# A change to a kernel

A Trainium2 kernel in raw Bass. Each change is traced through the code before it is run; then its result is given, and at the end why.

## The inputs

From the reference program:

~~~python
kernel_name = 'mk_adaln_d1_jaxref_r8_52db2d'
~~~

The reference program's inputs, by name, type and shape:

~~~text
L0_attn_x: float32 [8, 1024, 128]
L0_attn_Wq: float32 [128, 128]
L0_attn_Wk: float32 [128, 128]
L0_attn_Wv: float32 [128, 128]
L0_attn_Wbeta: float32 [128, 16]
L0_attn_b_beta: float32 [16]
L0_attn_Wo: float32 [128, 128]
L0_attn_b_o: float32 [128]
L0_attn_ln_g: float32 [128]
L0_attn_ln_b: float32 [128]
L0_ffn_ln_gamma: float32 [128]
L0_ffn_ln_beta: float32 [128]
L0_ffn_gate_w: float32 [8, 128]
L0_ffn_w1: float32 [8, 256, 128]
L0_ffn_w2: float32 [8, 128, 256]
L0_c: float32 [8, 128]
L0_wmod: float32 [128, 768]
~~~

## The kernel

This version passes the check below. Parts that the changes do not touch are left out, as marked.

~~~python
from contextlib import ExitStack
import concourse.bass as bass
from concourse import mybir
F32 = mybir.dt.float32
F32R = mybir.dt.float32r
U32 = mybir.dt.uint32
ALU = mybir.AluOpType
ACT = mybir.ActivationFunctionType
AX_X = mybir.AxisListType.X
P = 128
TILES = 4
TOK = TILES * P
# ... lines 13 to 15 left out
SPLIT = (0, 1, 3)
class Group:
# ... lines 18 to 24 left out
    def slot(self):
# ... lines 26 to 32 left out
def exists(group):
    return not isinstance(group.b, int) or group.number >= 0
def nth(group, per, n):
    return (2 * per) * group.b + (per * group.k + n)
def turn(group, by=16):
    return by * group.b + by * (group.k // 2 + 1)
def adaln_moe_kernel(nc, x, cT, wmod, wq, wk, wv, wbeta, b_beta, wo, vectors, gateT,
                     w1T, w2T, out):
    GROUPS = x.shape[0]
    BATCHES = cT.shape[1]
    HEADS = wbeta.shape[1]
    D = P // HEADS
    E = gateT.shape[1]
    assert GROUPS == 2 * BATCHES and E == 8
    with ExitStack() as ctx:
        def sb(name, shape, dt=F32):
            return ctx.enter_context(nc.sbuf_tensor(name, shape, dt))
        def psum(name, shape):
            return ctx.enter_context(nc.psum_tensor(name, shape, F32))
        def sem(name):
            return ctx.enter_context(nc.semaphore(name))
        up_ps = psum("up_ps", [P, 3, TOK])
        down_ps = psum("down_ps", [P, 2, TOK])
# ... lines 56 to 71 stand in the diff
        Q, K, V, BETA, OUT = range(5)
        wq_sb = sb("wq_sb", [P, P])
        wv_sb = sb("wv_sb", [P, P])
        wbeta_sb = sb("wbeta_sb", [P, HEADS])
        head_sums = sb("head_sums", [P, 2, HEADS])
        cols = sb("cols", [P, 6])
        half_b_beta = sb("half_b_beta", [P, 1])
# ... lines 79 to 94 left out
        scale_h = sb("scale_h", [P, BATCHES])
        rows = sb("rows", [P, BATCHES, 4, P])
        SCALE_A, SHIFT_A, SCALE_B, SHIFT_B = range(4)
        x_tm = sb("x_tm", [P, 2, TOK])
        ln1_bn = sb("ln1_bn", [P, TILES, 6])
        ln1_mv = sb("ln1_mv", [P, TILES, 2])
        ln1_ve = sb("ln1_ve", [P, TILES])
        ln1_r = sb("ln1_r", [P, TILES])
        ln1_neg = sb("ln1_neg", [P, TILES])
        ln1_nmr = sb("ln1_nmr", [P, TILES])
        n1_tm = sb("n1_tm", [P, TOK])
        h_cm = sb("h_cm", [P, TOK])
        h_hi = sb("h_hi", [P, TOK], F32R)
        h_lo = sb("h_lo", [P, TOK], F32R)
        beta_tanh = sb("beta_tanh", [P, TOK])
        beta_cm = sb("beta_cm", [P, TOK])
        vsum_cm = sb("vsum_cm", [P, TOK])
        kv_cm = sb("kv_cm", [P, TOK])
        state_cm = sb("state_cm", [P, 2, TOK])
        o_cm = sb("o_cm", [P, TOK])
        o_hi = sb("o_hi", [P, TOK], F32R)
        o_lo = sb("o_lo", [P, TOK], F32R)
        z_cm = sb("z_cm", [P, TOK])
        xb_tm = sb("xb_tm", [P, 2, TOK])
        lnz_bn = sb("lnz_bn", [P, TILES, 6])
# ... lines 120 to 125 stand in the diff
        ln2_bn = sb("ln2_bn", [P, TILES, 6])
# ... lines 127 to 132 stand in the diff
        ln3_bn = sb("ln3_bn", [P, TILES, 6])
        ln3_mv = sb("ln3_mv", [P, TILES, 2])
        ln3_ve = sb("ln3_ve", [P, TILES])
        ln3_r = sb("ln3_r", [P, TILES])
        raw_logits = sb("raw_logits", [P, TILES, E])
        scaled_logits = sb("scaled_logits", [P, TILES, E])
# ... lines 139 to 165 left out
        s_weights = {n: sem("loaded_" + n) for n in
                     ("c", "wmod", "wq", "wk", "wv", "wbeta", "wo", "cols", "gate", "w1", "w2")}
# ... lines 168 to 171 left out
        consts = sem("consts")
# ... lines 173 to 176 left out
        mod_cols_done = sem("mod_cols_done")
# ... lines 178 to 183 left out
        gate_split = sem("gate_split")
# ... lines 185 to 187 left out
        w2_hi_done = sem("w2_hi_done")
        w1_split = sem("w1_split")
        w2_split = sem("w2_split")
# ... lines 191 to 193 left out
        ln1_r_done = sem("ln1_r_done")
        ln1_neg_done = sem("ln1_neg_done")
        ln1_nmr_done = sem("ln1_nmr_done")
        n1_done = sem("n1_done")
        n1_turned = sem("n1_turned")
# ... lines 199 to 201 left out
        beta_ps_done = sem("beta_ps_done")
        v_ps_done = sem("v_ps_done")
        k_ps_done = sem("k_ps_done")
        q_ps_done = sem("q_ps_done")
        beta_tanh_done = sem("beta_tanh_done")
        vsum_done = sem("vsum_done")
        beta_done = sem("beta_done")
        kv_done = sem("kv_done")
        scan_done = sem("scan_done")
        o_done = sem("o_done")
        o_hi_done = sem("o_hi_done")
        o_lo_done = sem("o_lo_done")
        out_ps_done = sem("out_ps_done")
        z_done = sem("z_done")
        xb_done = sem("xb_done")
        z_turned = sem("z_turned")
        lnz_bn_done = sem("lnz_bn_done")
# ... lines 219 to 224 stand in the diff
        ln2_bn_done = sem("ln2_bn_done")
# ... lines 226 to 231 stand in the diff
        ln3_bn_done = sem("ln3_bn_done")
        ln3_mv_done = sem("ln3_mv_done")
        ln3_ve_done = sem("ln3_ve_done")
        ln3_r_done = sem("ln3_r_done")
        logits_ps_done = sem("logits_ps_done")
        logits_read = sem("logits_read")
# ... lines 238 to 254 left out
        comb_em_done = sem("comb_em_done")
        comb_spread = sem("comb_spread")
        h2_turned = sem("h2_turned")
# ... lines 258 to 268 left out
        out_done = sem("out_done")
        block = ctx.enter_context(nc.Block())
        def run(engine, slot):
            def step(experts, late, early):
                for s in range(E):
                    slot(s, experts, late, early)
# ... lines 275 to 286 left out
        def tile(t):
            return slice(t * P, (t + 1) * P)
        def tiles_of(rows):
            return lambda t: rows[:, tile(t)]
# ... lines 291 to 296 left out
        split_before = [sum(e < n for e in SPLIT) for n in range(E + 1)]
        NS = len(SPLIT)
        def first_of_all(g):
            return isinstance(g.b, int) and g.number == 0
        def has_next(g):
            return not (isinstance(g.b, int) and g.number + 1 >= GROUPS)
# ... lines 303 to 310 left out
        def batch_col(cols_of_batches, g):
            batch = g.batch
            return cols_of_batches[:, batch:batch + 1] if isinstance(batch, int) \
                else cols_of_batches[:, bass.ds(batch, 1)]
        def x2_of(g, first=0, width=TOK):
            start = (g.batch % 2) * (2 * TOK) + (g.slot * TOK + first)
            return x2_tm[:, start:start + width] if isinstance(start, int) else x2_tm[:, bass.ds(start, width)]
        def settle(engine):
            engine.nop(nofuse=True)
# ... lines 320 to 323 left out
        def gb_of(g):
            return batch_col(gates[:, 1, :], g)
        @block.sync
        def _(sp):
            def load_x(g):
                if exists(g - 2):
                    sp.wait_ge(n1_done, nth(g - 2, 1, 1))
                    settle(sp)
                    sp.wait_ge(xb_done, nth(g - 2, 1, 1))
                settle(sp)
                sp.dma_start(x_tm[:, g.slot, :], x[g.number]).then_inc(x_loaded[g.slot], 16)
# ... lines 335 to 344 left out
            sp.dma_start(w2[:], w2T).then_inc(s_weights["w2"], 16)
            def slot(s, experts, late, early):
                if s == 1 and early and has_next(early) and not first_of_all(early):
                    load_x(early + 1)
                if s == 0 and experts:
                    sp.wait_ge(comb_em_done, nth(experts, 1, 1))
                    settle(sp)
                    if exists(experts - 1):
                        sp.wait_ge(comb_spread, nth(experts - 1, E, E))
                        settle(sp)
# ... lines 355 to 357 left out
            def store(g):
                sp.wait_ge(out_done, nth(g, 1, 1))
                settle(sp)
                sp.dma_start(out[g.number], out_tm[:, g.slot, :]).then_inc(stored[g.slot], 16)
            run(sp, slot)
# ... lines 363 to 366 left out
        def _(pool):
            nc.gpsimd.memset(ident[:], 0.0).then_inc(ident_zero, 1)
            pool.wait_ge(ident_zero, 1)
            nc.gpsimd.affine_select(out=ident[:], in_=ident[:], compare_op=ALU.not_equal, fill=1.0, base=0,
                                    pattern=[[-1, P]], channel_multiplier=1).then_inc(consts, 1)
            nc.gpsimd.memset(minus_half[:], -0.5).then_inc(consts, 1)
# ... lines 373 to 379 stand in the diff
                nc.gpsimd.tensor_scalar(ve[:], mv[:, :, 1], 1.0, EPS, ALU.mult, ALU.add).then_inc(ve_done, 1)
                pool.wait_ge(ve_done, nth(g, 1, 1))
# ... lines 382 to 395 stand in the diff
                if e >= 4:
                    pool.wait_ge(scaled_done, nth(g, E, e - 3))
                elif exists(g - 1):
                    pool.wait_ge(scaled_done, nth(g - 1, E, e + 5))
                settle(pool)
                nc.gpsimd.partition_broadcast(comb_cm[:, e % 4, :], comb_row[0:1, e * TOK:(e + 1) * TOK], P)\
                    .then_inc(comb_spread, 1)
            def add_expert(g, e):
                pool.wait_ge(scaled_done, nth(g, E, e + 1))
                if e >= 2:
                    pool.wait_ge(sum_done, nth(g, E - 1, e - 1))
                nc.gpsimd.tensor_tensor(sum_cm[:, g.slot, :], sum_cm[:, g.slot, :], scaled_cm[:, e % 2, :], ALU.add)\
                    .then_inc(sum_done, 1)
            def slot(s, experts, late, early):
                if experts and s == 0 and exists(experts - 1):
                    add_expert(experts - 1, E - 1)
# ... lines 412 to 419 stand in the diff
                        pool.wait_ge(q_ps_done, nth(early - 1, 1, 1))
                    nc.gpsimd.tensor_tensor(h_lo[:], h_cm[:], h_hi[:].bitcast(F32), ALU.subtract)\
                        .then_inc(h_lo_done, 1)
                if experts:
                    if s == 0:
                        spread(experts, 0)
                    elif s == 1:
                        spread(experts, 1)
                        spread(experts, 2)
                    elif s < 7:
                        spread(experts, s + 1)
                    if s >= 2:
                        add_expert(experts, s - 1)
# ... lines 433 to 438 stand in the diff
                        elif first_of_all(early - 2):
                            pool.wait_ge(rows_done, BATCHES)
                        if exists(early - 2):
                            pool.wait_ge(x2_done, nth(early - 2, 1, 1))
# ... lines 443 to 450 stand in the diff
        @block.scalar
        def _(act):
            act.dma_start(cols[:, 1:6], vectors).then_inc(s_weights["cols"], 16)
# ... lines 454 to 460 stand in the diff
            def first_norm(g):
# ... lines 462 to 471 stand in the diff
                    act.wait_ge(up_done, nth(g, CHUNKS, c + 1))
                    if f == 0:
                        if e >= 2:
                            act.wait_ge(down_done, nth(g, E, e - 1))
                        elif exists(g - 1):
                            act.wait_ge(down_done, nth(g - 1, E, e + 7))
                    if e in SPLIT:
# ... lines 479 to 482 left out
            def gate_sum(g):
# ... lines 484 to 486 left out
                settle(act)
                nc.scalar.activation(gated_cm[:], sum_cm[:, g.slot, :], ACT.Copy, scale=gb_of(g))\
                    .then_inc(gated_done, 1)
            def copy_rows(b):
                act.wait_ge(rows_ps_done, b + 1)
                nc.scalar.activation(rows[:, b].rearrange("p w c -> p (w c)"), row_bank(b), ACT.Copy)\
                    .then_inc(rows_done, 1)
            def slot(s, experts, late, early):
                if late and first_of_all(late) and s < BATCHES - 1:
# ... lines 496 to 504 left out
                if experts and s == 0:
                    act.wait_ge(comb_turned, nth(experts, 1, 1))
                    if exists(experts - 1):
                        act.wait_ge(row_loaded, nth(experts - 1, 16, 16))
                    nc.scalar.activation(comb_em[:], ps2[0:E * TILES, 0:P], ACT.Copy).then_inc(comb_em_done, 1)
                if experts and s < 7:
# ... lines 511 to 517 stand in the diff
                if early:
                    if s == 0:
                        act.wait_ge(n1_turned, nth(early, 1, 1))
                        if first_of_all(early):
                            act.wait_ge(mod_cols_done, 1)
# ... lines 523 to 529 stand in the diff
                            act.wait_ge(q_ps_done, nth(early - 1, 1, 1))
                        nc.scalar.activation(h_hi[:], h_cm[:], ACT.Copy).then_inc(h_hi_done, 1)
                        if first_of_all(early):
# ... lines 533 to 538 stand in the diff
                        if exists(early - 1):
# ... lines 540 to 552 stand in the diff
                            act.wait_ge(out_ps_done, nth(early - 1, 1, 1))
                        nc.scalar.activation(o_hi[:], o_cm[:], ACT.Copy).then_inc(o_hi_done, 1)
                        if first_of_all(early):
                            copy_rows(0)
                if late:
                    if s == 4:
                        act.wait_ge(h2_turned, nth(late, 1, 1))
                        if exists(late - 2):
                            act.wait_ge(up_done, nth(late - 2, CHUNKS, CHUNKS))
                        nc.scalar.activation(h2_hi[:, late.slot, :], ps2[:], ACT.Copy).then_inc(h2_hi_done, 1)
                    if s == 6:
# ... lines 564 to 566 left out
                        nc.scalar.activation(exp_tanh[:], below[:], ACT.Tanh, scale=0.5 / 2 ** EXP_SQUARINGS)\
                            .then_inc(exp_tanh_done, 1)
            first_norm(Group(0, 0))
            run(act, slot)
            gate_sum(Group(BATCHES - 1, 1))
        @block.vector
        def _(dve):
            done = [0]
            def then(ins):
                done[0] += 1
                ins.then_inc(setup_step, 1)
                dve.wait_ge(setup_step, done[0])
            def first_stats(g):
                dve.wait_ge(x_loaded[g.slot], turn(g))
                stats(g, tiles_of(x_tm[:, g.slot, :]), ln1_bn, ln1_bn_done, ln1_mv, ln1_mv_done, ln1_nmr_done)
            def stats(g, src, bn, bn_done, mv, mv_done, mv_used):
                settle(dve)
                for t in range(TILES):
                    ins = nc.vector.bn_stats(bn[:, t, :], src(t))
                ins.then_inc(bn_done, 1)
                dve.wait_ge(bn_done, nth(g, 1, 1))
                if exists(g - 1):
                    dve.wait_ge(mv_used, nth(g - 1, 1, 1))
                settle(dve)
                for t in range(TILES):
                    ins = nc.vector.bn_aggr(mv[:, t, :], bn[:, t, :])
                ins.then_inc(mv_done, 1)
            first_stats(Group(0, 0))
            dve.wait_ge(silu_tanh_done, 1)
            then(nc.vector.tensor_scalar(c_sig[:], c_tanh[:], 0.5, 0.5, ALU.mult, ALU.add))
            nc.vector.tensor_tensor(silu_c[:], c_sb[:], c_sig[:], ALU.mult).then_inc(silu_done, 1)
            dve.wait_ge(s_weights["cols"], 32)
            nc.vector.tensor_scalar(half_b_beta[:], cols[:, 0:1], 0.5, None, ALU.mult).then_inc(half_b_beta_done, 1)
# ... lines 600 to 604 left out
            nc.vector.tensor_copy(by_head(attn_w[:, BETA, :]), repeated(wbeta_sb[:]))
            dve.wait_ge(s_weights["wv"], 16)
            nc.vector.tensor_reduce(head_sums[:, 0, :], by_head(wv_sb[:]), AX_X, ALU.add)
            dve.wait_ge(mods_ps_done, 1)
            nc.vector.tensor_copy(mods[:, 0, :], ps0[:, 0:BATCHES])
            nc.vector.tensor_scalar(scale_h[:], ps0[:, BATCHES:2 * BATCHES], 1.0, None, ALU.add)\
                .then_inc(mod_cols_done, 1)
            dve.wait_ge(s_weights["wq"], 16)
            then(nc.vector.tensor_reduce(head_sums[:, 1, :], by_head(wq_sb[:]), AX_X, ALU.add))
            nc.vector.tensor_copy(by_head(attn_w[:, V, :]), repeated(head_sums[:, 0, :]))
# ... lines 615 to 618 left out
            nc.vector.tensor_tensor(attn_lo[:], attn_w[:], attn_hi[:].bitcast(F32), ALU.subtract)\
                .then_inc(attn_split, 1)
            dve.wait_ge(mods_ps_done, 2)
            then(nc.vector.tensor_copy(mods[:, 2:].rearrange("p j b -> p (j b)"), ps2[:, 2 * BATCHES:6 * BATCHES]))
            gagb = mods[:, 2:6:3, :]
            then(nc.vector.tensor_scalar(sign[:], gagb, 0.0, 2.0, ALU.is_ge, ALU.mult))
            then(nc.vector.tensor_scalar(sign[:], sign[:], -1.0, None, ALU.add))
            then(nc.vector.tensor_tensor(size[:], gagb, sign[:], ALU.mult))
            nc.vector.scalar_tensor_tensor(out=gates[:], in0=size[:], scalar=GATE_FLOOR, in1=sign[:],
                                           op0=ALU.max, op1=ALU.mult).then_inc(gates_done, 1)
            nc.vector.tensor_scalar(row_cols[:, :, SCALE_B], mods[:, 4, :], 1.0, None, ALU.add)
            nc.vector.tensor_copy(row_cols[:, :, SHIFT_B], mods[:, 3, :])
            dve.wait_ge(gates_done, 1)
            nc.vector.tensor_scalar(row_cols[:, :, SCALE_A], gates[:, 0, :], cols[:, 4:5], None, ALU.mult)
            nc.vector.tensor_scalar(row_cols[:, :, SHIFT_A], gates[:, 0, :], cols[:, 5:6], None, ALU.mult)\
# ... lines 634 to 645 stand in the diff
                if e == 0:
                    if exists(g - 2):
                        dve.wait_ge(gated_done, nth(g - 2, 1, 1))
                    dst = sum_cm[:, g.slot, :]
                else:
                    if e >= 3:
# ... lines 652 to 654 left out
                    dst = scaled_cm[:, e % 2, :]
                nc.vector.tensor_tensor(dst, down_ps[:, e % 2, :], comb_cm[:, e % 4, :], ALU.mult)\
                    .then_inc(scaled_done, 1)
            def gelu_low(g, e):
                dve.wait_ge(gelu_done, nth(g, CHUNKS, 2 * e + 2))
                dve.wait_ge(gelu_hi_done, nth(g, 2 * NS, 2 * split_before[e] + 2))
                nc.vector.tensor_tensor(gelu_lo[:, e % 2], gelu_cm[:, e % 2], gelu_hi[:, e % 2].bitcast(F32),
                                        ALU.subtract).then_inc(gelu_lo_done, 1)
            def add_residual(g):
                dve.wait_ge(gated_turned, nth(g, 1, 1))
                if exists(g - 2):
                    dve.wait_ge(stored[g.slot], turn(g - 2))
                nc.vector.tensor_tensor(out_tm[:, g.slot, :], ps0[:], x2_of(g), ALU.add)\
# ... lines 668 to 678 stand in the diff
                    dve.wait_ge(beta_done, nth(early, 1, 1))
                    dve.wait_ge(kv_done, nth(early, 1, 1))
                    if exists(early - 2):
                        dve.wait_ge(o_done, nth(early - 2, 1, 1))
                    start = 0.0 if early.slot == 0 else state_cm[:, 0, TOK - 1:TOK]
                    nc.vector.tensor_tensor_scan(state_cm[:, early.slot, :], beta_cm[:], kv_cm[:], start,
                                                 ALU.mult, ALU.add).then_inc(scan_done, 1)
                    dve.wait_ge(scan_done, nth(early, 1, 1))
# ... lines 687 to 689 left out
                    nc.vector.tensor_tensor(o_cm[:], ps0[:], state_cm[:, early.slot, :], ALU.mult)\
                        .then_inc(o_done, 1)
                if s == 5:
                    dve.wait_ge(o_hi_done, nth(early, 1, 1))
                    nc.vector.tensor_tensor(o_lo[:], o_cm[:], o_hi[:].bitcast(F32), ALU.subtract)\
                        .then_inc(o_lo_done, 1)
                if s == 2 and first_of_all(early):
# ... lines 697 to 723 stand in the diff
                        dve.wait_ge(rows_done, 1)
                    elif first_of_all(late - 1):
                        dve.wait_ge(rows_done, BATCHES)
                    nc.vector.tensor_tensor(by_tile(nza_tm[:]), by_tile(nz_tm[:]), row_of(SCALE_A, late, TILES),
                                            ALU.mult).then_inc(nza_done, 1)
                    dve.wait_ge(nza_done, nth(late, 1, 1))
                    dve.wait_ge(xb_done, nth(late, 1, 1))
                    nc.vector.tensor_tensor(x2_of(late), nza_tm[:], xb_tm[:, late.slot, :], ALU.add)\
# ... lines 732 to 741 stand in the diff
                    dve.wait_ge(n2c_done, nth(late, 1, 1))
                    if exists(late - 1):
                        dve.wait_ge(h2_turned, nth(late - 1, 1, 1))
                    nc.vector.tensor_tensor(by_tile(h2_tm[:]), by_tile(n2c_tm[:]), row_of(SHIFT_B, late, TILES),
                                            ALU.add).then_inc(h2_done, 1)
                    dve.wait_ge(h2_done, nth(late, 1, 1))
                    stats(late, tiles_of(h2_tm), ln3_bn, ln3_bn_done, ln3_mv, ln3_mv_done, ln3_ve_done)
                if s == 6:
                    dve.wait_ge(logits_ps_done, nth(late, 1, 1))
                    dve.wait_ge(ln3_r_done, nth(late, 1, 1))
                    nc.vector.tensor_reduce(raw_logits[:], ps2[:, 0:2 * TILES * E]
                                            .rearrange("p (t w e) -> p t e w", w=2, e=E), AX_X, ALU.add)\
                        .then_inc(logits_read, 1)
                    dve.wait_ge(logits_read, nth(late, 1, 1))
                    nc.vector.tensor_tensor(scaled_logits[:], raw_logits[:],
                                            ln3_r[:].rearrange("p (t o) -> p t o", o=1).broadcast_to([P, TILES, E]),
                                            ALU.mult).then_inc(logits_scaled, 1)
                    dve.wait_ge(logits_scaled, nth(late, 1, 1))
                    nc.vector.tensor_tensor(logits[:], scaled_logits[:],
                                            gate_bias[:].rearrange("p (o e) -> p o e", o=1)
                                            .broadcast_to([P, TILES, E]), ALU.add).then_inc(logits_done, 1)
                    dve.wait_ge(logits_done, nth(late, 1, 1))
                    settle(dve)
                    for t in range(TILES):
                        ins = nc.vector.max(top[:, t, :], logits[:, t, :])
                    ins.then_inc(top_done, 1)
                    dve.wait_ge(top_done, nth(late, 1, 1))
                    nc.vector.tensor_tensor(below[:], logits[:], top[:, :, 0:1].broadcast_to([P, TILES, E]),
                                            ALU.subtract).then_inc(below_done, 1)
                    for t in range(TILES):
                        ins = nc.vector.max_index(top_ids[:, t, :], top[:, t, :], logits[:, t, :])
                    ins.then_inc(top_ids_done, 1)
# ... lines 774 to 779 left out
                    nc.vector.tensor_scalar(exp_den[:], exp_tanh[:], -1.0, 1.0, ALU.mult, ALU.add).then_inc(den_done, 1)
                    dve.wait_ge(is_top_done, nth(late, 1, 1))
                    nc.vector.tensor_tensor(chosen[:], is_first[:], is_second[:], ALU.add).then_inc(chosen_done, 1)
# ... lines 783 to 787 left out
                    nc.vector.scalar_tensor_tensor(out=powers[:, 0], in0=exp_tanh[:], scalar=1.0, in1=exp_rec[:],
                                                   op0=ALU.add, op1=ALU.mult).then_inc(root_done, 1)
                if s == 7:
                    dve.wait_ge(squared, nth(late, EXP_SQUARINGS, EXP_SQUARINGS))
                    dve.wait_ge(chosen_done, nth(late, 1, 1))
                    nc.vector.tensor_reduce(exp_sum[:], powers[:, EXP_SQUARINGS], AX_X, ALU.add)\
                        .then_inc(exp_sum_done, 1)
                    nc.vector.tensor_tensor(exp_chosen[:], powers[:, EXP_SQUARINGS], chosen[:], ALU.mult)\
                        .then_inc(exp_chosen_done, 1)
                    dve.wait_ge(exp_sum_done, nth(late, 1, 1))
                    nc.vector.reciprocal(exp_sum_rec[:], exp_sum[:]).then_inc(exp_sum_rec_done, 1)
                    dve.wait_ge(exp_sum_rec_done, nth(late, 1, 1))
                    dve.wait_ge(exp_chosen_done, nth(late, 1, 1))
                    if exists(late - 1):
                        dve.wait_ge(comb_turned, nth(late - 1, 1, 1))
                    nc.vector.tensor_tensor(comb_tm[:].rearrange("p e t -> p t e"), exp_chosen[:],
# ... lines 804 to 829 stand in the diff
                    gelu_low(late, 0)
            run(dve, slot)
            scale_expert(Group(BATCHES - 1, 1), E - 1)
            add_residual(Group(BATCHES - 1, 1))
        @block.tensor
        def _(pe):
            pe.wait_ge(s_weights["wmod"], 16)
            pe.wait_ge(silu_done, 1)
            for n in range(6):
                ins = nc.tensor.matmul((ps0 if n < 2 else ps2)[:, n * BATCHES:(n + 1) * BATCHES], wmod_sb[:, n * P:(n + 1) * P], silu_c[:],
                                       start=True, stop=True)
                if n in (1, 5):
                    ins.then_inc(mods_ps_done, 1)
            def product(dst, w_hi, w_lo, x_hi, x_lo):
                nc.tensor.matmul(dst, w_hi, x_hi, start=True, stop=False)
                nc.tensor.matmul(dst, w_lo, x_hi, start=False, stop=False)
                return nc.tensor.matmul(dst, w_hi, x_lo, start=False, stop=True)
            def turn_tiles(dst, src):
                for t in range(TILES):
                    ins = nc.tensor.transpose(dst[:, tile(t)], src[:, tile(t)], ident[:])
                return ins
            def project(dst, which, x_hi, x_lo):
                return product(dst, attn_hi[:, which, :], attn_lo[:, which, :], x_hi[:], x_lo[:])
            def up(g, e):
# ... lines 854 to 856 left out
                for f in range(2):
# ... lines 858 to 862 left out
                    product(up_ps[:, UP_BANK[c], :], w1_hi[:, w], w1_lo[:, w],
                            h2_hi[:, g.slot, :], h2_lo[:, g.slot, :]).then_inc(up_done, 1)
            def down(g, e):
# ... lines 866 to 869 left out
                dst = down_ps[:, e % 2, :]
                if e in SPLIT:
                    for f in range(2):
                        pe.wait_ge(gelu_hi_done, nth(g, 2 * NS, 2 * split_before[e] + f + 1))
                        nc.tensor.matmul(dst, w2_hi[:, e, f, :], gelu_hi[:, e % 2, f, :], start=f == 0, stop=False)
                        nc.tensor.matmul(dst, w2_lo[:, e, f, :], gelu_hi[:, e % 2, f, :], start=False, stop=False)
                    pe.wait_ge(gelu_lo_done, nth(g, NS, split_before[e] + 1))
                    for f in range(2):
                        ins = nc.tensor.matmul(dst, w2_hi[:, e, f, :], gelu_lo[:, e % 2, f, :], start=False,
                                               stop=f == 1)
                else:
                    for f in range(2):
                        pe.wait_ge(gelu_done, nth(g, CHUNKS, 2 * e + f + 1))
                        ins = nc.tensor.matmul(dst, w2[:, e, f, :], gelu_cm[:, e % 2, f, :], start=f == 0, stop=f == 1)
                ins.then_inc(down_done, 1)
            def turn_gated(g):
                pe.wait_ge(gated_done, nth(g, 1, 1))
                turn_tiles(ps0, gated_cm).then_inc(gated_turned, 1)
            def make_rows(b):
# ... lines 889 to 892 left out
                for j in range(4):
                    ins = nc.tensor.matmul(row_bank(b)[:, j * P:(j + 1) * P],
                                           row_cols[:, b, j:j + 1].broadcast_to([P, P]), ident[:],
                                           start=True, stop=True)
                ins.then_inc(rows_ps_done, 1)
            def slot(s, experts, late, early):
                if late and first_of_all(late) and s < BATCHES - 1:
# ... lines 900 to 902 left out
                if s == 0 and experts:
                    pe.wait_ge(comb_done, nth(experts, 1, 1))
                    nc.tensor.transpose(ps2[0:E * TILES, 0:P], comb_tm[:].rearrange("p e t -> p (e t)"), ident[:])\
                        .then_inc(comb_turned, 1)
                if s == 6 and late:
                    if not exists(late - 1):
                        pe.wait_ge(gate_split, 1)
                    pe.wait_ge(h2_lo_done, nth(late, 1, 1))
                    for t in range(TILES):
                        both = ps2[:, 2 * t * E:2 * (t + 1) * E]
                        nc.tensor.matmul(both, h2_hi[:, late.slot, tile(t)],
                                         gate_split_w[:].rearrange("p w e -> p (w e)"), start=True, stop=False)
                        ins = nc.tensor.matmul(both[:, 0:E], h2_lo[:, late.slot, tile(t)], gate_split_w[:, 0, :],
                                               start=False, stop=True)
                    ins.then_inc(logits_ps_done, 1)
                if s == 7 and late:
                    if not exists(late - 1):
                        pe.wait_ge(w1_split, 1)
# ... lines 921 to 939 stand in the diff
                            pe.wait_ge(o_done, nth(early, 1, 1))
                        turn_gated(experts - 1)
                    if early:
                        pe.wait_ge(o_hi_done, nth(early, 1, 1))
                        pe.wait_ge(o_lo_done, nth(early, 1, 1))
                        pe.wait_ge(kv_done, nth(early, 1, 1))
                        project(ps1[:], OUT, o_hi, o_lo).then_inc(out_ps_done, 1)
                if experts:
                    if s == 0 and not exists(experts - 1):
# ... lines 949 to 963 stand in the diff
                    pe.wait_ge(vsum_done, nth(early, 1, 1))
                    project(ps0[:], Q, h_hi, h_lo).then_inc(q_ps_done, 1)
                    if first_of_all(early):
                        make_rows(0)
                        pe.wait_ge(gate_gamma_done, 1)
                        nc.tensor.matmul(ps2[:, 0:E], mean_w[:], gate_gamma[:], start=True, stop=True)
                        nc.tensor.matmul(ps2[:, E:2 * E], cols[:, 3:4].broadcast_to([P, P]), gate[:],
                                         start=True, stop=True).then_inc(gate_ps_done, 1)
            run(pe, slot)
# ... lines 973 to 981 left out
    B, S, C = x.shape
    groups = B * S // TOK
    E, F, _ = a("ffn_w1").shape
# ... lines 985 to 1004 left out
~~~

## The check

Each version is built for the chip and then run in the instruction-level simulator with its race detector on. The run must end, and the outputs must be finite and agree with the reference within bounds. A version can fail by a data race, a semaphore race, a deadlock, NaN or inf, wrong values, a read of memory that it has not written, or a refusal by the build. The simulator fills memory that was never written with NaN and refuses most reads of bytes that still belong to an earlier tile.

## Change 1, to the kernel above

~~~diff
--- before.py
+++ after.py
@@ -56,16 +56,18 @@
         ps0 = psum("ps0", [P, TOK])
         ps1 = psum("ps1", [P, TOK])
         ps2 = psum("ps2", [P, TOK])
+        W2_SPLIT = max(SPLIT) + 1
         ident = sb("ident", [P, P])
         minus_half = sb("minus_half", [P, TILES])
+        half = sb("half", [P, 1])
         table_warm = sb("table_warm", [P, TILES])
         expert_ids = sb("expert_ids", [P, TILES, E])
         w1 = sb("w1", [P, E * 256])
         w1_hi = sb("w1_hi", [P, E * 256], F32R)
         w1_lo = sb("w1_lo", [P, E * 256], F32R)
         w2 = sb("w2", [P, E, 2, P])
-        w2_hi = sb("w2_hi", [P, E, 2, P], F32R)
-        w2_lo = sb("w2_lo", [P, E, 2, P], F32R)
+        w2_hi = sb("w2_hi", [P, W2_SPLIT, 2, P], F32R)
+        w2_lo = sb("w2_lo", [P, W2_SPLIT, 2, P], F32R)
         attn_w = sb("attn_w", [P, 5, P])
         attn_hi = sb("attn_hi", [P, 5, P], F32R)
         attn_lo = sb("attn_lo", [P, 5, P], F32R)
@@ -120,6 +122,8 @@
         lnz_mv = sb("lnz_mv", [P, TILES, 2])
         lnz_ve = sb("lnz_ve", [P, TILES])
         lnz_r = sb("lnz_r", [P, TILES])
+        lnz_neg = sb("lnz_neg", [P, TILES])
+        lnz_nmr = sb("lnz_nmr", [P, TILES])
         nz_tm = sb("nz_tm", [P, TOK])
         nza_tm = sb("nza_tm", [P, TOK])
         x2_tm = sb("x2_tm", [P, 4 * TOK])
@@ -127,6 +131,8 @@
         ln2_mv = sb("ln2_mv", [P, TILES, 2])
         ln2_ve = sb("ln2_ve", [P, TILES])
         ln2_r = sb("ln2_r", [P, TILES])
+        ln2_neg = sb("ln2_neg", [P, TILES])
+        ln2_nmr = sb("ln2_nmr", [P, TILES])
         n2_tm = sb("n2_tm", [P, TOK])
         n2c_tm = sb("n2c_tm", [P, TOK])
         h2_tm = sb("h2_tm", [P, TOK])
@@ -219,6 +225,8 @@
         lnz_mv_done = sem("lnz_mv_done")
         lnz_ve_done = sem("lnz_ve_done")
         lnz_r_done = sem("lnz_r_done")
+        lnz_neg_done = sem("lnz_neg_done")
+        lnz_nmr_done = sem("lnz_nmr_done")
         nz_done = sem("nz_done")
         nza_done = sem("nza_done")
         x2_done = sem("x2_done")
@@ -226,6 +234,8 @@
         ln2_mv_done = sem("ln2_mv_done")
         ln2_ve_done = sem("ln2_ve_done")
         ln2_r_done = sem("ln2_r_done")
+        ln2_neg_done = sem("ln2_neg_done")
+        ln2_nmr_done = sem("ln2_nmr_done")
         n2_done = sem("n2_done")
         n2c_done = sem("n2c_done")
         h2_done = sem("h2_done")
@@ -373,7 +383,8 @@
             nc.gpsimd.iota(expert_ids[:], pattern=[[0, TILES], [1, E]], base=0, channel_multiplier=0,
                            allow_small_or_imprecise_dtypes=True).then_inc(consts, 1)
             nc.gpsimd.memset(mean_w[:], 1.0 / P).then_inc(consts, 1)
-            pool.wait_ge(consts, 4)
+            nc.gpsimd.memset(half[:], 0.5).then_inc(consts, 1)
+            pool.wait_ge(consts, 5)
             def rstd(g, mv, mv_done, ve, ve_done, r, r_done, r_used):
                 pool.wait_ge(mv_done, nth(g, 1, 1))
                 settle(pool)
@@ -382,14 +393,15 @@
                 if exists(g - 1):
                     pool.wait_ge(r_used, nth(g - 1, 1, 1))
                 nc.gpsimd.tensor_tensor(r[:], ve[:], minus_half[:], ALU.pow).then_inc(r_done, 1)
+            def shift(g, mv, neg, neg_done, r, r_done, nmr, nmr_done):
+                nc.gpsimd.tensor_scalar(neg[:], mv[:, :, 0], -1.0, 0.0, ALU.mult, ALU.add).then_inc(neg_done, 1)
+                pool.wait_ge(neg_done, nth(g, 1, 1))
+                settle(pool)
+                pool.wait_ge(r_done, nth(g, 1, 1))
+                nc.gpsimd.tensor_tensor(nmr[:], neg[:], r[:], ALU.mult).then_inc(nmr_done, 1)
             def ln1_scales(g):
                 rstd(g, ln1_mv, ln1_mv_done, ln1_ve, ln1_ve_done, ln1_r, ln1_r_done, n1_done)
-                nc.gpsimd.tensor_scalar(ln1_neg[:], ln1_mv[:, :, 0], -1.0, 0.0, ALU.mult, ALU.add)\
-                    .then_inc(ln1_neg_done, 1)
-                pool.wait_ge(ln1_neg_done, nth(g, 1, 1))
-                settle(pool)
-                pool.wait_ge(ln1_r_done, nth(g, 1, 1))
-                nc.gpsimd.tensor_tensor(ln1_nmr[:], ln1_neg[:], ln1_r[:], ALU.mult).then_inc(ln1_nmr_done, 1)
+                shift(g, ln1_mv, ln1_neg, ln1_neg_done, ln1_r, ln1_r_done, ln1_nmr, ln1_nmr_done)
             def spread(g, e):
                 if e == 0:
                     pool.wait_ge(row_loaded, nth(g, 16, 16))
@@ -412,8 +424,10 @@
                 if late:
                     if s == 0:
                         rstd(late, lnz_mv, lnz_mv_done, lnz_ve, lnz_ve_done, lnz_r, lnz_r_done, nz_done)
+                        shift(late, lnz_mv, lnz_neg, lnz_neg_done, lnz_r, lnz_r_done, lnz_nmr, lnz_nmr_done)
                     if s == 2:
                         rstd(late, ln2_mv, ln2_mv_done, ln2_ve, ln2_ve_done, ln2_r, ln2_r_done, n2_done)
+                        shift(late, ln2_mv, ln2_neg, ln2_neg_done, ln2_r, ln2_r_done, ln2_nmr, ln2_nmr_done)
                 if early and s == 1:
                     pool.wait_ge(h_hi_done, nth(early, 1, 1))
                     if exists(early - 1):
@@ -433,6 +447,8 @@
                 if late and s == 4:
                     rstd(late, ln3_mv, ln3_mv_done, ln3_ve, ln3_ve_done, ln3_r, ln3_r_done, logits_scaled)
                 if early:
+                    if s == 4 and has_next(early):
+                        ln1_scales(early + 1)
                     if s == (7 if first_of_all(early) else 5):
                         if first_of_all(early):
                             pool.wait_ge(rows_done, 1)
@@ -443,8 +459,10 @@
                         settle(pool)
                         nc.gpsimd.tensor_tensor(by_tile(xb_tm[:, early.slot, :]), by_tile(x_tm[:, early.slot, :]),
                                                 row_of(SHIFT_A, early, TILES), ALU.add).then_inc(xb_done, 1)
-                    if s == 6 and has_next(early):
-                        ln1_scales(early + 1)
+                    if s == 5 and first_of_all(early):
+                        pool.wait_ge(w2_hi_done, 1)
+                        nc.gpsimd.tensor_tensor(w2_lo[:], w2[:, 0:W2_SPLIT], w2_hi[:].bitcast(F32), ALU.subtract)\
+                            .then_inc(w2_split, 1)
             ln1_scales(Group(0, 0))
             run(pool, slot)
             add_expert(Group(BATCHES - 1, 1), E - 1)
@@ -454,7 +472,7 @@
             act.dma_start(cols[:, 0:1], b_beta.rearrange("(h o) -> h o", o=1).broadcast_to([HEADS, D]))\
                 .then_inc(s_weights["cols"], 16)
             act.dma_start(gate[:], gateT).then_inc(s_weights["gate"], 16)
-            act.wait_ge(consts, 4)
+            act.wait_ge(consts, 5)
             nc.scalar.activation(table_warm[:], minus_half[:], ACT.Gelu)
             act.wait_ge(s_weights["c"], 16)
             nc.scalar.activation(c_tanh[:], c_sb[:], ACT.Tanh, scale=0.5).then_inc(silu_tanh_done, 1)
@@ -462,10 +480,12 @@
                 act.wait_ge(ln1_nmr_done, nth(g, 1, 1))
                 if exists(g - 1):
                     act.wait_ge(n1_turned, nth(g - 1, 1, 1))
+                normalize(n1_tm, tiles_of(x_tm[:, g.slot, :]), ln1_r, ln1_nmr, n1_done)
+            def normalize(dst, src, r, nmr, done):
                 for t in range(TILES):
-                    ins = nc.scalar.activation(n1_tm[:, tile(t)], x_tm[:, g.slot, tile(t)], ACT.Identity,
-                                               scale=ln1_r[:, t:t + 1], bias=ln1_nmr[:, t:t + 1])
-                ins.then_inc(n1_done, 1)
+                    ins = nc.scalar.activation(dst[:, tile(t)], src(t), ACT.Identity, scale=r[:, t:t + 1],
+                                               bias=nmr[:, t:t + 1])
+                ins.then_inc(done, 1)
             def gelu(g, e):
                 for f in range(2):
                     c = 2 * e + f
@@ -511,7 +531,18 @@
                     gelu(experts, s + 1)
                 if s == 7 and late:
                     gelu(late, 0)
-                if early and s == 7 and has_next(early):
+                if late and s == 1:
+                    act.wait_ge(lnz_nmr_done, nth(late, 1, 1))
+                    if exists(late - 1):
+                        act.wait_ge(nza_done, nth(late - 1, 1, 1))
+                    normalize(nz_tm, tiles_of(ps1), lnz_r, lnz_nmr, nz_done)
+                if late and s == 3:
+                    act.wait_ge(ln2_nmr_done, nth(late, 1, 1))
+                    if exists(late - 1):
+                        act.wait_ge(n2c_done, nth(late - 1, 1, 1))
+                    settle(act)
+                    normalize(n2_tm, lambda t: x2_of(late, t * P, P), ln2_r, ln2_nmr, n2_done)
+                if early and s == 6 and has_next(early):
                     first_norm(early + 1)
                 if s == 5 and experts and exists(experts - 1):
                     gate_sum(experts - 1)
@@ -523,7 +554,7 @@
                         if exists(early - 1):
                             act.wait_ge(z_done, nth(early - 1, 1, 1))
                         settle(act)
-                        nc.scalar.activation(h_cm[:], ps1[:], ACT.Identity, scale=batch_col(scale_h[:], early),
+                        nc.scalar.activation(h_cm[:], ps0[:], ACT.Identity, scale=batch_col(scale_h[:], early),
                                              bias=batch_col(mods[:, 0, :], early)).then_inc(h_done, 1)
                         act.wait_ge(h_done, nth(early, 1, 1))
                         if exists(early - 1):
@@ -533,6 +564,10 @@
                             act.wait_ge(s_weights["w1"], 16)
                             nc.scalar.activation(w1_hi[:], w1[:], ACT.Copy).then_inc(w1_hi_done, 1)
                     if s == 2:
+                        act.wait_ge(v_ps_done, nth(early, 1, 1))
+                        if exists(early - 1):
+                            act.wait_ge(kv_done, nth(early - 1, 1, 1))
+                        nc.scalar.activation(vsum_cm[:], ps0[:], ACT.Copy).then_inc(vsum_done, 1)
                         act.wait_ge(beta_ps_done, nth(early, 1, 1))
                         if first_of_all(early):
                             act.wait_ge(half_b_beta_done, 1)
@@ -540,13 +575,14 @@
                             act.wait_ge(beta_done, nth(early - 1, 1, 1))
                         nc.scalar.activation(beta_tanh[:], ps1[:], ACT.Tanh, scale=0.5, bias=half_b_beta[:])\
                             .then_inc(beta_tanh_done, 1)
-                        act.wait_ge(v_ps_done, nth(early, 1, 1))
+                        act.wait_ge(beta_tanh_done, nth(early, 1, 1))
                         if exists(early - 1):
-                            act.wait_ge(kv_done, nth(early - 1, 1, 1))
-                        nc.scalar.activation(vsum_cm[:], ps0[:], ACT.Copy).then_inc(vsum_done, 1)
+                            act.wait_ge(scan_done, nth(early - 1, 1, 1))
+                        nc.scalar.activation(beta_cm[:], beta_tanh[:], ACT.Identity, scale=0.5, bias=half[:])\
+                            .then_inc(beta_done, 1)
                         if first_of_all(early):
                             act.wait_ge(s_weights["w2"], 16)
-                            nc.scalar.activation(w2_hi[:], w2[:], ACT.Copy).then_inc(w2_hi_done, 1)
+                            nc.scalar.activation(w2_hi[:], w2[:, 0:W2_SPLIT], ACT.Copy).then_inc(w2_hi_done, 1)
                     if s == 5:
                         act.wait_ge(o_done, nth(early, 1, 1))
                         if exists(early - 1):
@@ -634,12 +670,7 @@
                 .then_inc(row_cols_done, 1)
             dve.wait_ge(s_weights["gate"], 16)
             nc.vector.tensor_scalar(gate_gamma[:], gate[:], cols[:, 2:3], None, ALU.mult).then_inc(gate_gamma_done, 1)
-            dve.wait_ge(consts, 4)
-            def normalize(dst, src, mv, r, n_done):
-                for t in range(TILES):
-                    ins = nc.vector.tensor_scalar(dst[:, tile(t)], src(t), mv[:, t, 0:1], r[:, t:t + 1],
-                                                  ALU.subtract, ALU.mult)
-                ins.then_inc(n_done, 1)
+            dve.wait_ge(consts, 5)
             def scale_expert(g, e):
                 dve.wait_ge(down_done, nth(g, E, e + 1))
                 dve.wait_ge(comb_spread, nth(g, E, e + 1))
@@ -668,11 +699,6 @@
                     .then_inc(out_done, 1)
             def early_work(s, early):
                 if s == 4:
-                    dve.wait_ge(beta_tanh_done, nth(early, 1, 1))
-                    if exists(early - 1):
-                        dve.wait_ge(scan_done, nth(early - 1, 1, 1))
-                    nc.vector.tensor_scalar(beta_cm[:], beta_tanh[:], 0.5, 0.5, ALU.mult, ALU.add)\
-                        .then_inc(beta_done, 1)
                     dve.wait_ge(k_ps_done, nth(early, 1, 1))
                     dve.wait_ge(vsum_done, nth(early, 1, 1))
                     nc.vector.tensor_tensor(kv_cm[:], ps1[:], vsum_cm[:], ALU.mult).then_inc(kv_done, 1)
@@ -697,27 +723,23 @@
                     dve.wait_ge(w1_hi_done, 1)
                     nc.vector.tensor_tensor(w1_lo[:], w1[:], w1_hi[:].bitcast(F32), ALU.subtract)\
                         .then_inc(w1_split, 1)
-                if s == 6 and first_of_all(early):
+                if s == 7:
+                    dve.wait_ge(out_ps_done, nth(early, 1, 1))
+                    if exists(early - 1):
+                        dve.wait_ge(z_turned, nth(early - 1, 1, 1))
+                    nc.vector.scalar_tensor_tensor(out=z_cm[:], in0=ps1[:], scalar=cols[:, 1:2], in1=h_cm[:],
+                                                   op0=ALU.add, op1=ALU.add).then_inc(z_done, 1)
+                if s == 7 and first_of_all(early):
                     dve.wait_ge(gate_ps_done, 1)
                     then(nc.vector.tensor_tensor(gate_mid[:], gate_gamma[:], ps2[:, 0:E], ALU.subtract))
                     nc.vector.tensor_copy(gate_bias[:], ps2[:, E:2 * E])
                     then(nc.vector.tensor_copy(gate_split_w[:, 0, :], gate_mid[:]))
                     nc.vector.tensor_tensor(gate_split_w[:, 1, :], gate_mid[:], gate_split_w[:, 0, :].bitcast(F32),
                                             ALU.subtract).then_inc(gate_split, 1)
-                if s == 7 and first_of_all(early):
-                    dve.wait_ge(w2_hi_done, 1)
-                    nc.vector.tensor_tensor(w2_lo[:], w2[:], w2_hi[:].bitcast(F32), ALU.subtract)\
-                        .then_inc(w2_split, 1)
-                if s == 7:
-                    dve.wait_ge(out_ps_done, nth(early, 1, 1))
-                    if exists(early - 1):
-                        dve.wait_ge(z_turned, nth(early - 1, 1, 1))
-                    nc.vector.scalar_tensor_tensor(out=z_cm[:], in0=ps1[:], scalar=cols[:, 1:2], in1=h_cm[:],
-                                                   op0=ALU.add, op1=ALU.add).then_inc(z_done, 1)
             def late_work(s, late):
                 if s == 0:
                     dve.wait_ge(z_turned, nth(late, 1, 1))
-                    stats(late, tiles_of(ps0), lnz_bn, lnz_bn_done, lnz_mv, lnz_mv_done, nz_done)
+                    stats(late, tiles_of(ps1), lnz_bn, lnz_bn_done, lnz_mv, lnz_mv_done, lnz_nmr_done)
                 if s == 1:
                     dve.wait_ge(nz_done, nth(late, 1, 1))
                     if not exists(late - 1):
@@ -732,10 +754,8 @@
                         .then_inc(x2_done, 1)
                 if s == 2:
                     dve.wait_ge(x2_done, nth(late, 1, 1))
-                    stats(late, lambda t: x2_of(late, t * P, P), ln2_bn, ln2_bn_done, ln2_mv, ln2_mv_done, n2_done)
+                    stats(late, lambda t: x2_of(late, t * P, P), ln2_bn, ln2_bn_done, ln2_mv, ln2_mv_done, ln2_nmr_done)
                 if s == 3:
-                    dve.wait_ge(ln2_r_done, nth(late, 1, 1))
-                    normalize(n2_tm, lambda t: x2_of(late, t * P, P), ln2_mv, ln2_r, n2_done)
                     dve.wait_ge(n2_done, nth(late, 1, 1))
                     nc.vector.tensor_tensor(by_tile(n2c_tm[:]), by_tile(n2_tm[:]), row_of(SCALE_B, late, TILES),
                                             ALU.mult).then_inc(n2c_done, 1)
@@ -804,26 +824,23 @@
                                             exp_sum_rec[:].rearrange("p (t o) -> p t o", o=1)
                                             .broadcast_to([P, TILES, E]), ALU.mult).then_inc(comb_done, 1)
             def slot(s, experts, late, early):
-                if s == 5 and late:
+                if s == (4 if late and first_of_all(late) else 5) and late:
                     dve.wait_ge(h2_hi_done, nth(late, 1, 1))
                     nc.vector.tensor_tensor(h2_lo[:, late.slot, :], ps2[:], h2_hi[:, late.slot, :].bitcast(F32),
                                             ALU.subtract).then_inc(h2_lo_done, 1)
-                if s == 1 and late:
-                    dve.wait_ge(lnz_r_done, nth(late, 1, 1))
-                    normalize(nz_tm, tiles_of(ps0), lnz_mv, lnz_r, nz_done)
                 if experts:
                     if s:
                         scale_expert(experts, s - 1)
                     elif exists(experts - 1):
                         scale_expert(experts - 1, E - 1)
-                if early and s == 6 and has_next(early):
+                if early and s == 3 and has_next(early):
                     first_stats(early + 1)
                 if late:
                     late_work(s, late)
+                if early:
+                    early_work(s, early)
                 if s == 7 and experts and exists(experts - 1):
                     add_residual(experts - 1)
-                if early:
-                    early_work(s, early)
                 if experts and s < 7 and s + 1 in SPLIT:
                     gelu_low(experts, s + 1)
                 if late and s == 7 and 0 in SPLIT:
@@ -921,19 +938,14 @@
                     up(late, 0)
                 if s == 0 and late:
                     pe.wait_ge(z_done, nth(late, 1, 1))
-                    turn_tiles(ps0, z_cm).then_inc(z_turned, 1)
+                    turn_tiles(ps1, z_cm).then_inc(z_turned, 1)
                 if s == 0 and early:
                     pe.wait_ge(n1_done, nth(early, 1, 1))
                     if not exists(early - 1):
-                        pe.wait_ge(consts, 4)
-                    turn_tiles(ps1, n1_tm).then_inc(n1_turned, 1)
-                if s == 4 and late:
-                    pe.wait_ge(h2_done, nth(late, 1, 1))
-                    if exists(late - 1):
-                        pe.wait_ge(comb_em_done, nth(late - 1, 1, 1))
-                    else:
-                        pe.wait_ge(gate_split, 1)
-                    turn_tiles(ps2, h2_tm).then_inc(h2_turned, 1)
+                        pe.wait_ge(consts, 5)
+                    if experts and exists(experts - 2):
+                        pe.wait_ge(out_done, nth(experts - 2, 1, 1))
+                    turn_tiles(ps0, n1_tm).then_inc(n1_turned, 1)
                 if s == 6:
                     if experts and exists(experts - 1):
                         if early:
@@ -949,15 +961,22 @@
                         pe.wait_ge(w2_split, 1)
                         pe.wait_ge(rows_done, BATCHES)
                     down(experts, s)
+                if s == 4 and late:
+                    pe.wait_ge(h2_done, nth(late, 1, 1))
+                    if exists(late - 1):
+                        pe.wait_ge(comb_em_done, nth(late - 1, 1, 1))
+                    else:
+                        pe.wait_ge(gate_split, 1)
+                    turn_tiles(ps2, h2_tm).then_inc(h2_turned, 1)
                 if s == 2 and early:
                     if not exists(early - 1):
                         pe.wait_ge(attn_split, 1)
                     pe.wait_ge(h_hi_done, nth(early, 1, 1))
                     pe.wait_ge(h_lo_done, nth(early, 1, 1))
-                    project(ps1[:], BETA, h_hi, h_lo).then_inc(beta_ps_done, 1)
+                    project(ps0[:], V, h_hi, h_lo).then_inc(v_ps_done, 1)
                     if late:
                         pe.wait_ge(nz_done, nth(late, 1, 1))
-                    project(ps0[:], V, h_hi, h_lo).then_inc(v_ps_done, 1)
+                    project(ps1[:], BETA, h_hi, h_lo).then_inc(beta_ps_done, 1)
                 if s == 3 and early:
                     pe.wait_ge(beta_tanh_done, nth(early, 1, 1))
                     project(ps1[:], K, h_hi, h_lo).then_inc(k_ps_done, 1)
~~~

### Trace

1. Hunks in order.
- `W2_SPLIT = 4`; `w2_hi`/`w2_lo` shrink from 8 to 4 experts; `half` [P,1] added.
- `lnz_neg`, `lnz_nmr`, `ln2_neg`, `ln2_nmr` and four semaphores added.
- Pool: memset of `half`, `consts` target 4 to 5; `shift` factored out and called for ln1, lnz, ln2.
- Pool: `ln1_scales(early + 1)` moves from s=6 to s=4; `w2_lo` subtraction arrives at s=5.
- ACT: `normalize` shared; nz at s=1 from ps1, n2 at s=3; `first_norm(early + 1)` at s=6.
- ACT: `h_cm` reads ps0, not ps1; vsum before beta_tanh; `beta_cm` made on ACT.
- DVE: normalize, beta and w2_lo removed; z_cm moved ahead; lnz stats read ps1; `mv_used` becomes the nmr semaphores; slot order changes.
- PE: z turned into ps1, n1 into ps0, with a wait on `out_done`; h2 turn placed after `down`; V and BETA swapped in order.

2. `w2` size. `SPLIT = (0, 1, 3)`, so the largest split index is 3 and the bound is 4. `down` uses `w2_hi[:, e, f, :]` only under `if e in SPLIT`; other experts read `w2`. The highest index, 3, fits. Pool's `w2_lo` has all-SBUF operands, waits `w2_hi_done`, and `w2_split` is awaited by PE before the first `down`. Space shrinks by 8 KiB per partition (2 × 4 × 2 × 128 × 4 bytes) and grows by far less. Closed.

3. `consts`. After `ident_zero`, the increments are affine_select, minus_half, iota, mean_w, half: five. Pool, ACT, DVE and PE all wait for 5. ACT's bias `half[:]` is therefore written before `beta_cm`. Closed.

4. Can `shift` overwrite data still in use? For lnz of group g, `rstd` first waits `nz_done` of g-1 (its `r_used`), so ACT's read of nmr g-1 is over before nmr g is written. `neg` is rewritten after that, and nz_done of g-1 itself needed nmr_done of g-1, hence the earlier read of `neg` had completed. `mv` is rewritten by DVE after nmr_done of g-1; nmr waits both neg_done and r_done, and r comes after ve_done, so both reads of `mv` are finished. The same chain serves ln2 and ln1. Closed.

5. Beta chain. ACT waits `beta_tanh_done` before `beta_cm`, and `scan_done` of early-1 before overwriting it. DVE's scan waits `beta_done`. `beta_tanh` is rewritten only after `beta_done` of early-1. `vsum_cm` waits `kv_done` of early-1. No gap here.

6. ps1 over a middle trip. Turn of z into ps1 waits `z_done` (DVE's read of the OUT product). bn_stats reads ps1, then ACT's normalize reads it after `lnz_nmr_done`, which follows `lnz_mv_done`, so the two readers do not meet. BETA waits `nz_done`; K waits `beta_tanh_done`; OUT waits `kv_done`. Every tenant is ordered.

7. ps0 over a middle trip. n1 turned at s=0, `h_cm` read, V written after `h_hi_done` (which follows h_done), vsum read, Q written after `vsum_done`, `o_cm` read, gated turned after `o_done` at s=6, residual read at s=7 giving `out_done` of experts-1. In the next trip that group is experts-2, and the new `pe.wait_ge(out_done, nth(experts - 2, 1, 1))` covers it. For trips without gated work, PE's s=6 wait on `o_hi_done` implies o_done. The steady state holds.

8. ps0 on the first trip. Which tenant stands in ps0 before the first n1 turn? The setup on PE writes `(ps0 if n < 2 else ps2)`: for n = 0 and 1 the mod products go to ps0, followed by `mods_ps_done`. DVE reads them in `nc.vector.tensor_copy(mods[:, 0, :], ps0[:, 0:BATCHES])` and in the `scale_h` instruction, which carries `mod_cols_done`. Does PE wait for `mod_cols_done` before turning n1 into ps0?

9. PE's first slot: `pe.wait_ge(n1_done, nth(early, 1, 1))`, then `pe.wait_ge(consts, 5)` as `not exists(early - 1)`, then `turn_tiles(ps0, n1_tm)`. The experts condition is false at this point. So only `n1_done` = 1 and `consts` = 5 could order the write. The unprinted PE slot lines sit under `late and first_of_all(late)` or under `experts and s < 7`, neither of which applies to the first early trip.

10. What does the first `n1_done` imply? ACT's `first_norm(Group(0, 0))` waits `ln1_nmr_done`; before it ACT waits `consts` and the `c` load. Pool's `ln1_scales(Group(0, 0))` waits `ln1_mv_done`. DVE produces that in `first_stats(Group(0, 0))`, its opening work, before `silu_tanh_done`, the cols work, the wbeta copy, the wait on the wv load, and the ps0 reads. Thus n1_done does not depend on any DVE instruction after the stats. `mod_cols_done` is awaited only by ACT, after `n1_turned`, which is too late to hold PE's write.

11. Before the change that turn went to ps1, which holds no mod columns, and the first new ps0 write was V behind `h_hi_done`, itself behind `mod_cols_done`. The change moves n1 to ps0 and drops that protection. The transposes cover all 512 columns, so they include the columns DVE reads. PE's write and DVE's two reads in bank ps0 have no order. The Trainium skill's PSUM page says that TensorE writing and VectorE reading the same bank and quadrant together is a collision, and that engines need a semaphore between them.

12. Remaining places, briefly. ps2's setup tenants are not moved. `h_cm` still waits `z_done` of early-1. No cycle appears in the moves: Pool s=4 needs DVE's s=3 stats, ACT s=6 needs Pool s=4, and DVE's z at s=7 needs PE's s=6 OUT. GpSimd operands added are all in SBUF.

13. Weighing: the one open fault is step 10's missing order between the first n1 turn and the reads of the mod columns. It exists in the dependency graph on every schedule; clobbered mods would be a consequence on some timings. The forecast is a data race on ps0 in the setup phase.

Verdict before the run: it fails with a data race (chance of passing: 4 in 100).

### Result

The version failed with a data race.

~~~text
PsumBankConflict: PSUM bank conflict (core 0): PE WRITE(ps0) and the earlier DVE READ(ps0) both use PSUM bank 5, partitions 0-31, and nothing orders them: the earlier instruction is DVE instruction #15 and engine PE is only synchronized with DVE instructions through #10.
Prior Instruction I-2081 : DVE TensorScalarPtr out=[dt.float32@scale_h_set:[[8, 128], [1, 8]]] in=[dt.float32@ps0_set+8:[[512, 128], [1, 8]], 1] op0=AluOpType.add reverse0=False op1=AluOpType.bypass reverse1=False apply_transpose=False is_tensor_scalar_addr=False is_scalar_tensor_tensor=False is_tensor_tensor_scan=False negate_second_output=False  update:S[mod_cols_done]++1
Current Instruction I-3659 :  PE Matmult wait:S[consts]>=5 out=[dt.float32@ps0_set:[[512, 128], [1, 128]]] in=[dt.float32@ident_set:[[128, 128], [1, 128]], dt.float32@n1_tm_set:[[512, 128], [1, 128]]] start_tensor_calc=True stop_tensor_calc=True is_transpose=True tile_size=(128, 128) tile_position=(0, 0) 
~~~

## Trying a fix

Steps 8 to 11 found this fault. DVE instruction #15 is the `scale_h` read carrying `mod_cols_done`; the PE transpose into `ps0`, bank 5, knows DVE only through #10 and carries only the `consts` wait. PE must wait for `mod_cols_done` there.

~~~diff
--- before.py
+++ after.py
@@ -944,4 +944,5 @@
                     if not exists(early - 1):
                         pe.wait_ge(consts, 5)
+                        pe.wait_ge(mod_cols_done, 1)
                     if experts and exists(experts - 2):
                         pe.wait_ge(out_done, nth(experts - 2, 1, 1))
~~~

The `scale_h` instruction follows the `mods` copy on DVE, so its increment covers both reads of `ps0`. It needs only setup work and the first `mods_ps_done`, which PE issues before its slots, so the wait closes no cycle. The count is 1 and sits under `not exists(early - 1)`, so it acts once. Space is unchanged. The remaining risk is a second fault among the moved `ps0`, `ps1` and `ps2` tenants that the first error hid. Chance of passing: 85 in 100.

The patched version passed the check.

The run confirms that the one added wait was enough for this check; the patched version was not run on a chip. It cures the fault: the reads finish before the first n1 transpose writes `ps0`. What it gives up is the overlap of that turn with DVE's setup, the wait for the `wv` load included. No other printed place shows the same slip, and no hunk was tested alone.

## Why change 1 failed

The deciding rule is on the Trainium skill's PSUM page: a TensorE write that meets a VectorE read in one bank and quadrant is a hardware error, and nothing arbitrates. A chip could collide, or overwrite the columns before they are read; not run.

In the passing kernel n1 was turned into `ps1`. The first V product in `ps0` waited for `h_hi_done`, which follows ACT's wait on `mod_cols_done`.

The trace in hindsight. Steps 8 to 11 decided it, and the patched version bears their finding out. Step 9 holds a false statement: "only `n1_done` = 1 and `consts` = 5 could order the write". PE's block also opens with `pe.wait_ge(silu_done, 1)`, a DVE increment. It reaches only `silu_c`, the tenth DVE instruction after four `bn_stats`, four `bn_aggr` and `c_sig`, so the finding stands. The result settles the doubt left by unprinted setup lines: no wait there covers the `scale_h` read.

To carry over. When a change moves a product to another PSUM bank, list that bank's setup tenants too, and check that the first write into it is ordered after all their readers, directly or through a chain of waits; an order after the old bank's readers alone is not enough.
